# A change to a kernel

A Trainium2 kernel in Tile for eight cores. Each change is traced through the code before it is run; then its result is given, and at the end why.

## The inputs

From the reference program:

~~~python
kernel_name = 'mk_seq_postln_d1_jaxref_r8_0f6d5a'
~~~

The reference program's inputs, by name, type and shape, before any split over the cores:

~~~text
L0_attn_x: bfloat16 [2, 1024, 512]
L0_attn_Wq: bfloat16 [512, 512]
L0_attn_Wk: bfloat16 [512, 128]
L0_attn_Wv: bfloat16 [512, 128]
L0_attn_Wo: bfloat16 [512, 512]
L0_ffn_gate_w: bfloat16 [16, 512]
L0_ffn_w_gate_up: bfloat16 [16, 256, 512]
L0_ffn_w_down: bfloat16 [16, 512, 128]
L0_ffn_shared_w_gate_up: bfloat16 [1024, 512]
L0_ffn_shared_w_down: bfloat16 [512, 512]
~~~

## The kernel

This version passes the check below.

~~~python
import numpy as np
import ml_dtypes
from contextlib import ExitStack
import concourse.bass as bass
from concourse import mybir
BF = mybir.dt.bfloat16
F16 = mybir.dt.float16
F32 = mybir.dt.float32
E = mybir.EngineType
ACTF = mybir.ActivationFunctionType
ALU = mybir.AluOpType
PSUM = bass.MemoryType.PSUM
ALL = ("core_a", "core_b", "hbm")
GROUPS = [list(range(8))]
S = 1024
PE_MASK = (0,)
D = 512
EPS = 1e-5
def input_shard_spec():
    return {
        "L0_attn_x": ("core_a", None, None),
        "L0_ffn_w_gate_up": (ALL, None, None),
        "L0_ffn_w_down": (ALL, None, None),
        "L0_ffn_shared_w_gate_up": (ALL, None),
        "L0_ffn_shared_w_down": (ALL, None),
    }
def _tables():
    inv = 1.0 / 10000.0 ** (np.arange(0, 16, 2, dtype=np.float64) / 16)
    ang = np.arange(S, dtype=np.float64)[None, :] * inv[:, None]
    cos, sin = np.cos(ang), np.sin(ang)
    tab = np.zeros((32, S), np.float64)
    for d in range(16):
        tab[d] = cos[d // 2]
        tab[16 + d] = sin[d // 2] * (1.0 if d % 2 == 0 else -1.0)
    tab = np.tile(tab, (4, 1)).astype(np.float16)
    p = np.arange(128)[:, None]
    i = np.arange(32)[None, :]
    per = []
    for c in range(4):
        keep = p <= 4 * i + c
        mask = np.concatenate([np.where(keep, 0.0, -1e30), keep], 1).astype(ml_dtypes.bfloat16).view(np.float16)
        per.append(np.concatenate([tab[:, 256 * c : 256 * c + 256], tab[:, c::4], mask], 1))
    ident = np.eye(128)
    perm = np.zeros((128, 128))
    for j in range(4):
        for d in range(16):
            perm[32 * j + d, 32 * j + d] = 1
            perm[32 * j + 16 + (d ^ 1), 32 * j + d] = 1
            perm[32 * j + (d ^ 1), 32 * j + 16 + d] = 1
            perm[32 * j + 16 + d, 32 * j + 16 + d] = 1
    cst = np.concatenate([ident, perm], 1).astype(ml_dtypes.bfloat16)
    return np.ascontiguousarray(np.stack(per)), cst
def kernel(tc, ins, outs):
    nc = tc.nc
    x, Wq, Wk, Wv, Wo = (ins["L0_attn_" + n] for n in ("x", "Wq", "Wk", "Wv", "Wo"))
    gate_w, wgu, wd, sgu, sd = (
        ins["L0_ffn_" + n] for n in ("gate_w", "w_gate_up", "w_down", "shared_w_gate_up", "shared_w_down")
    )
    out = outs[0]
    per, cst = _tables()
    per_d = nc.inline_tensor(per, name="per_c")
    cst_d = nc.inline_tensor(cst, name="cst_c")
    pid = nc.partition_id()
    c = pid % 4
    ab = pid // 4
    with ExitStack() as st:
        const = st.enter_context(tc.tile_pool(name="const", bufs=1))
        att = st.enter_context(tc.tile_pool(name="att", bufs=1))
        early = st.enter_context(tc.tile_pool(name="early", bufs=1))
        first_cm = tc.tile_pool(name="first", bufs=1, reuse_waits="tile")
        first = first_cm.__enter__()
        misc = st.enter_context(tc.tile_pool(name="misc", bufs=2, space=PSUM))
        ybank = st.enter_context(tc.tile_pool(name="ybank", bufs=1, space=PSUM))
        start_cm = tc.tile_pool(name="start", bufs=5, space=PSUM, reuse_waits="tile")
        startp = start_cm.__enter__()
        st.enter_context(tc.manual_schedule(engines={E.PE, E.Pool, E.DVE, E.Activation}))
        def mt(shape, dt=F32):
            return misc.tile(shape, dt, tag="m", name="m")
        def ps_tile(shape, dt=F32):
            return startp.tile(shape, dt, tag="p", name="p")
        kg = [const.tile([128, 8, 256], F16, name=f"kg{G}") for G in range(2)]
        vg = const.tile([128, 8, 256], F16, name="vg")
        gs = const.tile([128, 8, 768], BF, name="gs")
        ge = [const.tile([128, 8, 1536], BF, name=f"ge{e}") for e in range(2)]
        every = [const.tile([128, 8, D], BF, name="ev0")] + [
            const.tile([128, 8, D // 2], BF, name=f"ev{h}") for h in (1, 2)
        ]
        shared = [kg[0], vg, kg[1], gs, *ge, *every]
        cc = st.enter_context(
            tc.collective(replica_groups=GROUPS, shared_outs=[t[:] for t in shared], sems=9)
        )
        def allgather(n, src):
            dst = shared[n]
            inc = cc.remote_dma_broadcast_einops(
                dst[:], src, remote_sem=cc.sems[n], repeat="R p f -> S p R f"
            )
            cc.wait_inc(cc.sems[n], inc, acquire=[dst[:]])
        cs = const.tile([128, 256], BF, name="cs")
        nc.scalar.dma_start(out=cs[:], in_=cst_d[:, :])
        ident, perm = cs[:, 0:128], cs[:, 128:256]
        wk = first.tile([128, 4, 128], BF, name="wk")
        nc.scalar.dma_start(out=wk[:], in_=Wk[:, :].rearrange("(k p) n -> p k n", p=128))
        xk = first.tile([128, 2, D], BF, name="xk")
        nc.sync.dma_start(
            out=xk[:], in_=x[0, :, :].rearrange("(c b p) h -> c p b h", c=4, p=128)[bass.ds(c, 1)].squeeze(0)
        )
        wv = first.tile([128, 4, 128], BF, name="wv")
        nc.sync.dma_start(out=wv[:], in_=Wv[:, :].rearrange("(k p) n -> p k n", p=128))
        pc = const.tile([128, 576], F16, name="pc")
        nc.sync.dma_start(out=pc[:], in_=per_d[:, :, :][bass.ds(c, 1)].squeeze(0))
        m01 = pc[:, 544:576].bitcast(BF)
        tk, tq, mk = pc[:, 0:256], pc[:, 256:512], pc[:, 512:544].bitcast(BF)
        wq = first.tile([128, 4, 512], BF, name="wq")
        nc.sync.dma_start(out=wq[:], in_=Wq[:, :].rearrange("(k p) n -> p k n", p=128))
        xo = const.tile([128, 2, D], BF, name="xo")
        nc.sync.dma_start(
            out=xo[:], in_=x[0, :, :].rearrange("(t p c) h -> c p t h", c=4, p=128)[bass.ds(c, 1)].squeeze(0)
        )
        sgu_n = early.tile([128, D], BF, name="sgu_n")
        nc.sync.dma_start(out=sgu_n[:], in_=sgu[:, :])
        sd_n = early.tile([64, D], BF, name="sd_n")
        nc.sync.dma_start(out=sd_n[:], in_=sd[:, :])
        zz = const.tile([128, 512], BF, name="zz")
        nc.vector.memset(zz[:], 0.0)
        pw = const.tile([128, 1], F32, name="pw")
        nc.gpsimd.memset(pw[:], -0.5)
        vaug = const.tile([128, 8, 8, 32], F16, name="vaug")
        nc.gpsimd.memset(vaug[:], 1.0)
        KT = [att.tile([128, 4, S], F16, name=f"KT{G}") for G in range(2)]
        QT = [att.tile([128, 4, 256], F16, name=f"QT{G}") for G in range(2)]
        ptz = {off: att.tile([128, 16, 128], BF, name=f"ptz{off}") for off in (32, 64, 96)}
        for G in range(2):
            nc.vector.memset(KT[G][:].rearrange("p j k -> p (j k)").bitcast(F32), 0.0)
        for off in ptz:
            nc.gpsimd.memset(ptz[off][:, :, 0:off], 0.0)
        idf = const.tile([128, 128], F32, name="idf")
        nc.vector.tensor_copy(idf[:], ident)
        ident16 = const.tile([128, 128], F16, name="ident16")
        nc.vector.tensor_copy(ident16[:], ident)
        def spin(n, alloc=ps_tile, w=256):
            ps = alloc([128, 512])
            for _ in range(n):
                nc.tensor.matmul(ps[:, 0:w], zz[:, 0:128], zz[:, 0:w], start=True, stop=True)
        spin(9, w=512)
        wkd = first.tile([128, 32, 2, 16], BF, name="wkd")
        wqd = first.tile([128, 32, 2, 16, 4], BF, name="wqd")
        wkd_v = wkd[:].rearrange("p (k G j) s d -> p k G (j s d)", k=4, G=2)
        wqd_v = wqd[:].rearrange("p (k G j) s d e -> p k G e (j s d)", k=4, G=2)
        for s_, eng in ((0, nc.vector.tensor_copy), (1, nc.scalar.copy)):
            eng(wkd[:, :, s_, :], wk[:].rearrange("p k (g d) -> p (k g) d", d=16))
        wqd_g = wqd[:].rearrange("p (k G j) s d e -> p G s k j d e", k=4, G=2)
        wq_g = wq[:].rearrange("p k (G j e d) -> p G k j d e", G=2, j=4, e=4)
        def dup_q(eng, G, s_):
            for k in range(4):
                eng(wqd_g[:, G, s_, k], wq_g[:, G, k])
        def xposes(dst, src):
            for b, eng in ((0, nc.vector.tensor_copy), (1, nc.scalar.copy)):
                ps = ps_tile([128, 4, 128], BF)
                for k in range(4):
                    nc.tensor.transpose(ps[:, k, :], src[:, b, 128 * k : 128 * k + 128], ident)
                eng(dst[:, :, 128 * b : 128 * b + 128], ps[:])
        xkT = first.tile([128, 4, 256], BF, name="xkT")
        xposes(xkT, xk)
        spin(4)
        kab = first.tile([128, 2, 256], F16, name="kab")
        for G in range(2):
            ps = ps_tile([128, 256])
            for k in range(4):
                nc.tensor.matmul(ps[:], wkd_v[:, k, G], xkT[:, k, :], start=k == 0, stop=k == 3)
            nc.vector.tensor_mul(kab[:, G], ps[:], tk)
        psv = ps_tile([128, 2, 128])
        for b in range(2):
            for k in range(4):
                nc.tensor.matmul(
                    psv[:, b, :], xkT[:, k, 128 * b : 128 * b + 128], wv[:, k, :], start=k == 0, stop=k == 3
                )
        km = [first.tile([128, 256], F16, name=f"km{G}") for G in range(2)]
        vm = first.tile([128, 256], F16, name="vm")
        for G, eng in ((0, nc.vector.tensor_copy), (1, nc.scalar.copy)):
            ps = ps_tile([128, 256])
            nc.tensor.matmul(ps[:], perm, kab[:, G], start=True, stop=True)
            if G == 1:
                nc.scalar.copy(vm[:], psv[:].rearrange("p b n -> p (b n)"))
            eng(km[G][:], ps[:])
        allgather(0, km[0][:])
        allgather(1, vm[:])
        allgather(2, km[1][:])
        dup_q(nc.vector.tensor_copy, 0, 0)
        dup_q(nc.scalar.copy, 0, 1)
        xoT = first.tile([128, 4, 256], BF, name="xoT")
        spin(8)
        xposes(xoT, xo)
        dup_q(nc.vector.tensor_copy, 1, 0)
        dup_q(nc.scalar.copy, 1, 1)
        gu_n = early.tile([128, 4, D], BF, name="gu_n")
        nc.scalar.dma_start(out=gu_n[:], in_=wgu[:, :, :].rearrange("e (b p) h -> p (e b) h", p=128))
        wd_n = early.tile([128, 8, 128], BF, name="wd_n")
        nc.scalar.dma_start(out=wd_n[:], in_=wd[:, :, :].rearrange("e (b p) i -> p (e b) i", p=128))
        gw_n = early.tile([16, D], BF, name="gw_n")
        nc.scalar.dma_start(out=gw_n[:], in_=gate_w[:, :])
        wo = const.tile([128, 4, D], BF, name="wo")
        nc.scalar.dma_start(out=wo[:], in_=Wo[:, :].rearrange("(k p) n -> p k n", p=128))
        def keys(G, eng, js):
            src = kg[G][:].rearrange("p (a r) f -> p a r f", a=2)
            for j in js:
                rows = slice(32 * j, 32 * j + 32)
                eng(
                    KT[G][rows, j, :].rearrange("p (r t) -> p r t", r=4),
                    src[rows, bass.ds(ab, 1)].squeeze(1),
                )
        def queries(G, alloc):
            for e2 in range(2):
                ps = alloc([128, 2, 256])
                for e in range(2):
                    for k in range(4):
                        nc.tensor.matmul(
                            ps[:, e, :], wqd_v[:, k, G, 2 * e2 + e], xoT[:, k, :], start=k == 0, stop=k == 3
                        )
                    if e == 0:
                        yield
                nc.vector.tensor_mul(
                    QT[G][:, 2 * e2 : 2 * e2 + 2, :], ps[:], tq.unsqueeze(1).to_broadcast([128, 2, 256])
                )
                yield
        keys(0, nc.vector.tensor_copy, (0, 1))
        keys(0, nc.gpsimd.tensor_copy, (2,))
        keys(0, nc.scalar.copy, (3,))
        for _ in queries(0, ps_tile):
            pass
        vgb = vg[:].rearrange("p (a r) f -> p a r f", a=2)[:, bass.ds(ab, 1)].squeeze(1)
        vgb = vgb.rearrange("p r (b g d) -> p (r b) g d", b=2, g=8)
        nc.vector.tensor_copy(vaug[:, :, :, 0:16], vgb)
        me = [early.tile([128, 1536], BF, name=f"me{e}") for e in range(2)]
        gT = const.tile([128, 4, 16], F32, name="gT")
        def expert_chunks():
            ms = early.tile([128, 768], BF, name="ms")
            ps = mt([128, 768], BF)
            for k in range(4):
                nc.tensor.transpose(ps[:, 128 * k : 128 * k + 128], sgu_n[:, 128 * k : 128 * k + 128], ident)
            for s in range(4):
                nc.tensor.transpose(
                    ps[:, 512 + 64 * s : 576 + 64 * s], sd_n[:, 128 * s : 128 * s + 128], ident[0:64, 0:64]
                )
            nc.vector.tensor_copy(ms[:], ps[:])
            allgather(3, ms[:])
            yield
            for e in range(2):
                ps = mt([128, 4, 2, 128], BF)
                for k in range(4):
                    for b in range(2):
                        nc.tensor.transpose(ps[:, k, b, :], gu_n[:, 2 * e + b, 128 * k : 128 * k + 128], ident)
                    if k == 1:
                        yield
                nc.vector.tensor_copy(me[e][:, 0:1024], ps[:].rearrange("p k b i -> p (k b i)"))
                yield
                ps = mt([128, 512], BF)
                for b in range(4):
                    nc.tensor.transpose(ps[:, 128 * b : 128 * b + 128], wd_n[:, 4 * e + b, :], ident)
                nc.vector.tensor_copy(me[e][:, 1024:1536], ps[:])
                allgather(4 + e, me[e][:])
                yield
            ps = mt([128, 4, 16], BF)
            for k in range(4):
                nc.tensor.transpose(ps[:, k, :], gw_n[:, 128 * k : 128 * k + 128], ident[0:16, 0:16])
            nc.vector.tensor_copy(gT[:], ps[:])
            yield
        sgu_g = gs[:, :, 0:512].rearrange("p r (k i) -> p r k i", k=4)
        sd_g = gs[:, :, 512:768].rearrange("p r (s h) -> p s r h", s=4)
        gu_g = [g[:, :, 0:1024].rearrange("p r (k i) -> p r k i", k=4) for g in ge]
        wd_g = [g[:, :, 1024:1536] for g in ge]
        start_cm.__exit__(None, None, None)
        def units(half):
            if half == 0:
                return [(half, G, kbs) for G in range(2) for kbs in ((0,), (1,), (2, 3))]
            return [(half, G, kbs) for G in range(2) for kbs in ((0,), (1,), (2,), (3,), (4,), (5,), (6, 7))]
        on = [att.tile([128, 2, 16, 16], F16, name=f"on{h}") for h in range(2)]
        class Attn:
            def __init__(self, spool, pvpool):
                self.spool, self.pvpool = spool, pvpool
                self.pts = {}
            @staticmethod
            def geom(u):
                half, G, kbs = u
                pos = 0
                for kb in kbs:
                    off = max(0, 32 * kb - 128 * half)
                    yield kb, off, 128 - off, 32 * kb >= 128 * half, pos
                    pos += 4 * (128 - off)
            def scores(self, u, jp):
                half, G, kbs = u
                sp = self.spool.tile([128, 2, 512], F32, name="sp")
                def cols(a, pos, n):
                    return sp[:, a, pos : pos + 4 * n].rearrange("p (e n) -> p e n", e=4)
                blocks = list(self.geom(u))
                for a in range(2):
                    todo = [(kb, off, n, diag, pos, m) for m in (0, 1) for kb, off, n, diag, pos in blocks if not m or (diag and half in PE_MASK)]
                    for x_, (kb, off, n, diag, pos, m) in enumerate(todo):
                        flags = dict(start=x_ == 0, stop=x_ == len(todo) - 1)
                        if m:
                            nc.tensor.matmul(
                                cols(a, pos, n)[:, :, 0:32], ident, mk.unsqueeze(1).to_broadcast([128, 4, 32]), **flags
                            )
                        else:
                            nc.tensor.matmul(
                                cols(a, pos, n),
                                KT[G][:, 2 * jp + a, 128 * kb : 128 * kb + 128],
                                QT[G][:, :, 128 * half + off : 128 * half + 128],
                                **flags,
                            )
                for kb, off, n, diag, pos in self.geom(u):
                    w = pos + 4 * n
                    if jp == 0:
                        self.pts[u, kb] = ptz[off] if off else att.tile([128, 16, 128], BF, name="pt", tag="pt", bufs=3)
                    nc.scalar.activation(
                        self.pts[u, kb][:, 8 * jp : 8 * jp + 8, off:128].rearrange("p (a e) n -> p a e n", a=2),
                        sp[:, :, pos:w].rearrange("p a (e n) -> p a e n", e=4),
                        ACTF.Exp,
                        scale=0.25,
                    )
            def values(self, u):
                half, G, kbs = u
                if kbs[0] == 0:
                    self.pv = self.pvpool.tile([128, 16, 32], F32, name="pv")
                last = kbs[-1] == (3 if half == 0 else 7)
                for kb, off, n, diag, pos in self.geom(u):
                    pt = self.pts[u, kb]
                    if diag and half not in PE_MASK:
                        d = pt[:, :, off : off + 32]
                        nc.vector.tensor_mul(d, d, m01.unsqueeze(1).to_broadcast([128, 16, 32]))
                    for j in range(4):
                        for e in range(4):
                            nc.tensor.matmul(
                                self.pv[:, 4 * j + e, 0:17],
                                pt[:, 4 * j + e, :],
                                vaug[:, kb, 4 * G + j, 0:17],
                                start=kb == 0 and j == 0 and e == 0,
                                stop=last and kb == kbs[-1] and j == 3 and e == 3,
                            )
                if last:
                    rs = att.tile([128, 16], F32, name="rs", bufs=2)
                    nc.vector.reciprocal(rs[:], self.pv[:, :, 16])
                    nc.vector.tensor_mul(
                        on[half][:, G], self.pv[:, :, 0:16], rs[:].unsqueeze(2).to_broadcast([128, 16, 16])
                    )
        def layernorm(dst, src, lo=0, hi=None):
            stt = work.tile([128, 6], F32, name="stt")
            nc.vector.bn_stats(stt[:], src)
            mv = work.tile([128, 2], F32, name="mv")
            nc.vector.bn_aggr(mv[:], stt[:])
            rstd = work.tile([128, 1], F32, name="rstd")
            nc.gpsimd.tensor_scalar_add(rstd[:], mv[:, 1:2], EPS)
            nc.gpsimd.tensor_tensor(rstd[:], rstd[:], pw[:], ALU.pow)
            def apply():
                for d, s in zip(dst, [src] if len(dst) == 1 else [src[:, 0:256], src[:, 256:512]]):
                    nc.vector.tensor_scalar(d, s, mv[:, 0:1], rstd[:], ALU.subtract, ALU.mult)
            return apply
        class Post:
            def __init__(self, half, alloc):
                self.half, self.alloc = half, alloc
            def flip(self):
                of = on[self.half][:].rearrange("p G h d -> p (G h d)")
                ps = self.alloc([128, 4, 128], F16)
                idh = ident16[:]
                for k in range(4):
                    nc.tensor.transpose(ps[:, k, :], of[:, 128 * k : 128 * k + 128], idh)
                oT = work.tile([128, 4, 128], F16, name="oT")
                (nc.scalar.copy if self.half else nc.vector.tensor_copy)(oT[:], ps[:])
                self.oT = oT
            def proj(self):
                ps = self.alloc([128, 512], F32)
                for k in range(4):
                    nc.tensor.matmul(ps[:], self.oT[:, k, :], wo[:, k, :], start=k == 0, stop=k == 3)
                r = work.tile([128, 512], F32, name="r", tag="r")
                nc.vector.tensor_add(r[:], ps[:], xo[:, self.half, :])
                self.x1 = work.tile([128, 512], F32, name="x1")
                self.ln = layernorm([self.x1[:]], r[:])
            def xT(self):
                ps = self.alloc([128, 4, 128], F32)
                for k in range(4):
                    nc.tensor.transpose(ps[:, k, :], self.x1[:, 128 * k : 128 * k + 128], idf[:])
                self.x1T = work.tile([128, 4, 128], F16, name="x1T")
                x1Tf = self.x1Tf = work.tile([128, 4, 128], F32, name="x1Tf", bufs=1)
                if self.half:
                    nc.scalar.copy(self.x1T[:], ps[:])
                    nc.vector.tensor_copy(x1Tf[:], ps[:])
                else:
                    nc.vector.tensor_copy(x1Tf[:], ps[:])
                    nc.vector.tensor_copy(self.x1T[:], x1Tf[:])
            def route(self):
                lg = self.alloc([128, 16], F32)
                for k in range(4):
                    nc.tensor.matmul(lg[:], self.x1Tf[:, k, :], gT[:, k, :], start=k == 0, stop=k == 3)
                l = work.tile([128, 16], F32, name="l")
                nc.vector.tensor_copy(l[:], lg[:])
                m8 = work.tile([128, 8], F32, name="m8")
                nc.vector.max(m8[:], l[:])
                nm = work.tile([128, 1], F32, name="nm")
                nc.vector.tensor_scalar_mul(nm[:], m8[:, 0:1], -1.0)
                p = work.tile([128, 16], F32, name="p")
                nc.scalar.activation(p[:], l[:], ACTF.Exp, bias=nm[:])
                self.rt = l, m8, p
            def route2(self):
                l, m8, p = self.rt
                pm = work.tile([128, 16], F32, name="pm")
                den = work.tile([128, 1], F32, name="den")
                nc.vector.scalar_tensor_tensor(
                    pm[:], l[:], m8[:, 1:2], p[:], ALU.is_ge, ALU.mult, accum_out=den[:]
                )
                rd = work.tile([128, 1], F32, name="rd")
                nc.vector.reciprocal(rd[:], den[:])
                self.cb = work.tile([128, 16], BF, name="cb")
                nc.vector.tensor_scalar(self.cb[:], pm[:], rd[:], 0.5, ALU.mult, ALU.mult)
            def cT(self):
                ps = self.alloc([16, 128], BF)
                nc.tensor.transpose(ps[:], self.cb[:], ident)
                self.cbT = work.tile([16, 128], BF, name="cbT")
                nc.vector.tensor_copy(self.cbT[:], ps[:])
                self.cw = work.tile([128, 2, 8, 128], BF, name="cw")
            def cwb(self, q):
                ps = self.alloc([128, 4, 128], F32)
                for i in range(4):
                    e = 2 * (4 * (q % 2) + i) + q // 2
                    nc.tensor.matmul(ps[:, i, :], ident[0:16, e : e + 1].to_broadcast([16, 128]), self.cbT[:], start=True, stop=True)
                (nc.scalar.copy if self.half else nc.vector.tensor_copy)(self.cw[:, q // 2, 4 * (q % 2) : 4 * (q % 2) + 4, :], ps[:])
        class Ffn:
            def __init__(self, post, gpool, ypool):
                self.post, self.gpool, self.ypool = post, gpool, ypool
                self.gu = []
                self.deep = False
            def gate_up(self, batch, which, q):
                if q == 0:
                    self.gu = self.gu[:which] + [self.gpool()]
                dst = self.gu[which]
                for k in range(4):
                    if batch == 0:
                        lw = sgu_g[:, 4 * which + q, k, :]
                    else:
                        lw = gu_g[(batch - 1) // 2][:, 4 * ((batch - 1) % 2) + q, k, 128 * which : 128 * which + 128]
                    nc.tensor.matmul(
                        dst[:, 128 * q : 128 * q + 128], lw, self.post.x1T[:, k, :], start=k == 0, stop=k == 3
                    )
                if which == 1 and q == 1:
                    self.s2 = work.tile([128, 512], BF, name="s2")
                    nc.vector.scalar_tensor_tensor(self.s2[:], self.th[:], 1.0, self.gu[0], ALU.add, ALU.mult)
                    if batch:
                        b = batch - 1
                        cwv = self.post.cw[:, b // 2, 4 * (b % 2) : 4 * (b % 2) + 4, :]
                        s3 = work.tile([128, 512], BF, name="s3")
                        nc.vector.tensor_mul(s3[:], self.s2[:], cwv.rearrange("p e t -> p (e t)"))
                        self.s2 = s3
                if q < 3:
                    return
                if which == 0:
                    th = work.tile([128, 512], BF, name="th")
                    nc.scalar.activation(th[:], dst, ACTF.Tanh, scale=0.5)
                    self.th = th
                    return
                a = work.tile([128, 4, 128], BF, name="a")
                af = a[:].rearrange("p e t -> p (e t)")
                if batch == 0:
                    nc.vector.scalar_tensor_tensor(af, self.s2[:], 0.5, dst, ALU.mult, ALU.mult)
                else:
                    for h in (0, 1) if batch == 4 and self.post.half else (slice(0, 512),):
                        h = slice(256 * h, 256 * h + 256) if isinstance(h, int) else h
                        nc.vector.tensor_mul(af[:, h], self.s2[:, h], dst[:, h])
                self.a = a
            def down(self, batch, q, a):
                if batch == 0:
                    if q == 0:
                        self.y = self.ypool()
                    rhs = sd_g[:, q]
                else:
                    b = batch - 1
                    rhs = wd_g[b // 2][:, 4 * (b % 2) + q, :]
                nc.tensor.matmul(
                    self.y, a[:, q, :], rhs, start=batch == 0 and q == 0, stop=batch == 4 and q == 3
                )
            def chunks(self):
                prev = None
                for batch in range(6):
                    g = [("g", batch, 0, q) for q in range(4)] if batch < 5 else []
                    u = [("g", batch, 1, q) for q in range(4)] if batch < 5 else []
                    pa = prev
                    dn = [("d", batch - 1, q, pa) for q in range(4)] if pa is not None else []
                    ch = g + u + dn if self.deep else g + dn + u
                    for i, t in enumerate(ch):
                        if t[0] == "g":
                            self.gate_up(*t[1:])
                        else:
                            self.down(*t[1:])
                        yield
                    prev = self.a
            def finish(self, pieces):
                r2 = work.tile([128, 512], F32, name="r2", tag="r")
                nc.vector.tensor_add(r2[:], self.y, self.post.x1[:])
                fin = work.tile([128, 512], BF, name="fin")
                w = 512 // len(pieces)
                parts = [fin[:, w * i : w * i + w] for i in range(len(pieces))]
                layernorm(parts, r2[:])()
                half = self.post.half
                for i, (n, part) in enumerate(zip(pieces, parts)):
                    allgather(n, part)
                for i, n in enumerate(pieces):
                    for b in range(2):
                        nc.sync.dma_start(
                            out=out[b, 512 * half : 512 * half + 512, w * i : w * i + w].rearrange(
                                "(p c) h -> p c h", c=4
                            ),
                            in_=shared[n][:, 4 * b : 4 * b + 4, :],
                        )
        def take(gen, n):
            for _ in range(n):
                if next(gen, "end") == "end":
                    return False
            return True
        def yalloc(shape, dt=F32):
            return ybank.tile(shape, dt, tag="y", name="y")
        post = [Post(0, mt), Post(1, None)]
        def ytile():
            return ybank.tile([128, 512], F32, tag="y", name="y")[:]
        fA = Ffn(post[0], lambda: mt([128, 512])[:], ytile)
        pa = post[0]
        def ffn_a():
            pa.alloc = yalloc
            fA.deep = True
            yield from fA.chunks()
        seq = units(0) + units(1)
        n_a = len(units(0))
        ex = expert_chunks()
        fill = ffn_a()
        with tc.tile_pool(name="spool", bufs=2, space=PSUM, reuse_waits="tile") as spool, tc.tile_pool(
            name="pvpool", bufs=1, space=PSUM, reuse_waits="tile"
        ) as pvpool:
            at = Attn(spool, pvpool)
            at.scores(seq[0], 0)
            at.scores(seq[0], 1)
            q1 = queries(1, mt)
            take(q1, 2)
            at.scores(seq[1], 0)
            keys(1, nc.gpsimd.tensor_copy, range(4))
            side = [pa.route, pa.route2, pa.cT] + [lambda q=q: pa.cwb(q) for q in range(4)]
            for i, u in enumerate(seq):
                if i + 1 < len(seq):
                    at.scores(seq[i + 1], 1)
                at.values(u)
                if i + 2 < len(seq):
                    at.scores(seq[i + 2], 0)
                if i == 0:
                    take(q1, 3)
                    first_cm.__exit__(None, None, None)
                    work = st.enter_context(tc.tile_pool(name="work", bufs=2, reuse_waits="tile"))
                elif i <= 5:
                    take(ex, (1, 2, 1, 0, 1)[i - 1])
                elif i == 6:
                    take(ex, 1)
                    pa.flip()
                elif i == 7:
                    take(ex, 1)
                    pa.proj()
                elif i == 8:
                    take(ex, 2)
                elif i == 9:
                    pa.ln()
                    pa.xT()
                else:
                    if i > 10 and side:
                        side.pop(0)()
                    take(fill, 2)
        with tc.tile_pool(name="xpool", bufs=5, space=PSUM, reuse_waits="tile") as xpool:
            def xt(shape, dt=F32):
                return xpool.tile(shape, dt, tag="x", name="x")
            p = post[1]
            p.alloc = xt
            fA.gpool, fA.deep = (lambda: xt([128, 512])[:]), True
            fB = Ffn(p, fA.gpool, ytile)
            fB.deep = True
            gB = fB.chunks()
            def rest():
                while take(fill, 1):
                    yield
                for _ in range(8):
                    take(gB, 1)
                    yield
            r = rest()
            for f, n in (
                (p.flip, 3),
                (p.proj, 9),
                (lambda: p.ln(), 4),
                (p.xT, 5),
                (p.route, 6),
                (p.route2, 4),
                (p.cT, 3),
                (lambda: p.cwb(0), 2),
                (lambda: p.cwb(1), 2),
                (lambda: p.cwb(2), 2),
                (lambda: p.cwb(3), 0),
            ):
                f()
                take(r, n)
            while take(r, 1):
                pass
            fA.finish([6])
            for _ in gB:
                pass
            fB.finish([7, 8])
~~~

## The check

Each version is built for the chip and then run in the instruction-level simulator with its race detector on. The run must end, and the outputs must be finite and agree with the reference within bounds. A version can fail by a data race, a semaphore race, a deadlock, NaN or inf, wrong values, a read of memory that it has not written, or a refusal by the build. The simulator fills memory that was never written with NaN and refuses most reads of bytes that still belong to an earlier tile. Tile gives a tile its slot at its first write; tiles of one tag take their slots in the order in which the code first writes them, while other ready work may be reordered; a deadlock over slots is found when the kernel is built. The race detector takes semaphore waits and drains, with what follows from them, as order. Queue order serves between TensorE's matmuls and transposes, except in the row-tile case below; on another engine it does not order a compute instruction's write after an earlier compute instruction's read, whatever the distance. It also counts as data races, when nothing orders them, two engines on one PSUM bank and 32-partition quadrant, reads included; two matmuls from different row tiles of one tiling mode into one bank and quadrant; and two Pool instructions in which different Q7 cores both read or both write the same 16 partitions, the cores being counted from each operand's start partition. A wait on an engine's compute instruction covers its earlier compute instructions. Most reads of SBUF or PSUM bytes last written under another tensor's name are refused, padding included.

## Change 1, to the kernel above

~~~diff
--- before.py
+++ after.py
@@ -3,6 +3,7 @@
 from contextlib import ExitStack
 import concourse.bass as bass
 from concourse import mybir
+AX = mybir.AxisListType.X
 BF = mybir.dt.bfloat16
 F16 = mybir.dt.float16
 F32 = mybir.dt.float32
@@ -13,9 +14,11 @@
 ALL = ("core_a", "core_b", "hbm")
 GROUPS = [list(range(8))]
 S = 1024
-PE_MASK = (0,)
 D = 512
 EPS = 1e-5
+QK_SCALE = 0.125
+EXP_SCALE = 0.25 / QK_SCALE**2
+MAX_SCORE = 80.0
 def input_shard_spec():
     return {
         "L0_attn_x": ("core_a", None, None),
@@ -32,13 +35,12 @@
     for d in range(16):
         tab[d] = cos[d // 2]
         tab[16 + d] = sin[d // 2] * (1.0 if d % 2 == 0 else -1.0)
-    tab = np.tile(tab, (4, 1)).astype(np.float16)
+    tab = (np.tile(tab, (4, 1)) * QK_SCALE).astype(np.float16)
     p = np.arange(128)[:, None]
     i = np.arange(32)[None, :]
     per = []
     for c in range(4):
-        keep = p <= 4 * i + c
-        mask = np.concatenate([np.where(keep, 0.0, -1e30), keep], 1).astype(ml_dtypes.bfloat16).view(np.float16)
+        mask = np.where(p <= 4 * i + c, 0.0, -1e30).astype(ml_dtypes.bfloat16).view(np.float16)
         per.append(np.concatenate([tab[:, 256 * c : 256 * c + 256], tab[:, c::4], mask], 1))
     ident = np.eye(128)
     perm = np.zeros((128, 128))
@@ -48,7 +50,8 @@
             perm[32 * j + 16 + (d ^ 1), 32 * j + d] = 1
             perm[32 * j + (d ^ 1), 32 * j + 16 + d] = 1
             perm[32 * j + 16 + d, 32 * j + 16 + d] = 1
-    cst = np.concatenate([ident, perm], 1).astype(ml_dtypes.bfloat16)
+    groups = np.repeat(np.eye(4), 32, 0)
+    cst = np.concatenate([ident, perm, groups], 1).astype(ml_dtypes.bfloat16)
     return np.ascontiguousarray(np.stack(per)), cst
 def kernel(tc, ins, outs):
     nc = tc.nc
@@ -95,9 +98,9 @@
                 dst[:], src, remote_sem=cc.sems[n], repeat="R p f -> S p R f"
             )
             cc.wait_inc(cc.sems[n], inc, acquire=[dst[:]])
-        cs = const.tile([128, 256], BF, name="cs")
+        cs = const.tile([128, 260], BF, name="cs")
         nc.scalar.dma_start(out=cs[:], in_=cst_d[:, :])
-        ident, perm = cs[:, 0:128], cs[:, 128:256]
+        ident, perm, groups = cs[:, 0:128], cs[:, 128:256], cs[:, 256:260]
         wk = first.tile([128, 4, 128], BF, name="wk")
         nc.scalar.dma_start(out=wk[:], in_=Wk[:, :].rearrange("(k p) n -> p k n", p=128))
         xk = first.tile([128, 2, D], BF, name="xk")
@@ -106,9 +109,8 @@
         )
         wv = first.tile([128, 4, 128], BF, name="wv")
         nc.sync.dma_start(out=wv[:], in_=Wv[:, :].rearrange("(k p) n -> p k n", p=128))
-        pc = const.tile([128, 576], F16, name="pc")
+        pc = const.tile([128, 544], F16, name="pc")
         nc.sync.dma_start(out=pc[:], in_=per_d[:, :, :][bass.ds(c, 1)].squeeze(0))
-        m01 = pc[:, 544:576].bitcast(BF)
         tk, tq, mk = pc[:, 0:256], pc[:, 256:512], pc[:, 512:544].bitcast(BF)
         wq = first.tile([128, 4, 512], BF, name="wq")
         nc.sync.dma_start(out=wq[:], in_=Wq[:, :].rearrange("(k p) n -> p k n", p=128))
@@ -293,7 +295,7 @@
                     return sp[:, a, pos : pos + 4 * n].rearrange("p (e n) -> p e n", e=4)
                 blocks = list(self.geom(u))
                 for a in range(2):
-                    todo = [(kb, off, n, diag, pos, m) for m in (0, 1) for kb, off, n, diag, pos in blocks if not m or (diag and half in PE_MASK)]
+                    todo = [(kb, off, n, diag, pos, m) for m in (0, 1) for kb, off, n, diag, pos in blocks if diag or not m]
                     for x_, (kb, off, n, diag, pos, m) in enumerate(todo):
                         flags = dict(start=x_ == 0, stop=x_ == len(todo) - 1)
                         if m:
@@ -315,7 +317,7 @@
                         self.pts[u, kb][:, 8 * jp : 8 * jp + 8, off:128].rearrange("p (a e) n -> p a e n", a=2),
                         sp[:, :, pos:w].rearrange("p a (e n) -> p a e n", e=4),
                         ACTF.Exp,
-                        scale=0.25,
+                        scale=EXP_SCALE,
                     )
             def values(self, u):
                 half, G, kbs = u
@@ -324,9 +326,6 @@
                 last = kbs[-1] == (3 if half == 0 else 7)
                 for kb, off, n, diag, pos in self.geom(u):
                     pt = self.pts[u, kb]
-                    if diag and half not in PE_MASK:
-                        d = pt[:, :, off : off + 32]
-                        nc.vector.tensor_mul(d, d, m01.unsqueeze(1).to_broadcast([128, 16, 32]))
                     for j in range(4):
                         for e in range(4):
                             nc.tensor.matmul(
@@ -528,6 +527,90 @@
         n_a = len(units(0))
         ex = expert_chunks()
         fill = ffn_a()
+        sq = [att.tile([128, 2, S], BF, name=f"sq{G}") for G in range(2)]
+        flag = att.tile([1, 1], mybir.dt.int32, name="flag")
+        mwide = att.tile([128, 224], BF, name="mwide")
+        def squares(G):
+            q = QT[G][:].rearrange("p e q -> p (e q)")
+            nc.vector.tensor_mul(sq[G][:, 0], q, q)
+            k = kg[G][:].rearrange("p (a r) f -> p a r f", a=2)[:, bass.ds(ab, 1)].squeeze(1)
+            nc.vector.tensor_mul(sq[G][:, 1].rearrange("p (r t) -> p r t", r=4), k, k)
+        def norms():
+            ps = mt([128, 2, 16, 4])
+            for i in range(32):
+                X, G, ch = i // 16, i // 8 % 2, i % 8
+                nc.tensor.matmul(
+                    ps[:, X, i % 16, :], sq[G][:, X, 128 * ch : 128 * ch + 128], groups, start=i == 0, stop=i == 31
+                )
+            mx = att.tile([128, 2], F32, name="mx")
+            nc.vector.reduce_max(mx[:], ps[:].rearrange("p x c j -> p x (c j)"), axis=AX)
+            return mx
+        def bound(mx):
+            ps = mt([1, 2, 128])
+            for X in range(2):
+                nc.tensor.matmul(ps[:, X, :], mx[:, X : X + 1], idf[:], start=X == 0, stop=X == 1)
+            m2 = att.tile([1, 2], F32, name="m2")
+            nc.vector.reduce_max(m2[:], ps[:], axis=AX)
+            pr = att.tile([1, 1], F32, name="pr")
+            nc.vector.tensor_mul(pr[:], m2[:, 0:1], m2[:, 1:2])
+            nc.vector.tensor_single_scalar(flag[:], pr[:], (MAX_SCORE / EXP_SCALE) ** 2, ALU.is_le)
+        def exact_attention(half, alloc):
+            nc.vector.memset(mwide[:, 0:96], -1e30)
+            nc.vector.tensor_copy(mwide[:, 96:128], mk)
+            nc.vector.memset(mwide[:, 128:224], 0.0)
+            nkb = 4 if half == 0 else 8
+            for G in range(2):
+                for h in range(16):
+                    segs = []
+                    mx = att.tile([128, 2], F32, name="xm", bufs=2)
+                    for g in range(nkb // 4):
+                        ps = alloc([128, 512])
+                        segs.append(ps)
+                        diag = [kb for kb in range(4 * g, 4 * g + 4) if 32 * kb >= 128 * half]
+                        nc.tensor.matmul(
+                            ps[:],
+                            QT[G][:, h % 4, 128 * half : 128 * half + 128],
+                            KT[G][:, h // 4, 512 * g : 512 * g + 512],
+                            start=True,
+                            stop=not diag,
+                        )
+                        for kb in diag:
+                            off = 32 * kb - 128 * half
+                            nc.tensor.matmul(
+                                ps[:, 128 * (kb % 4) : 128 * (kb % 4) + 128],
+                                mwide[:, 96 - off : 224 - off],
+                                ident,
+                                start=False,
+                                stop=kb == diag[-1],
+                            )
+                        nc.vector.reduce_max(mx[:, g : g + 1], ps[:], axis=AX)
+                    if nkb == 8:
+                        nc.vector.tensor_max(mx[:, 0:1], mx[:, 0:1], mx[:, 1:2])
+                    nm = att.tile([128, 1], F32, name="xn", bufs=2)
+                    nc.vector.tensor_scalar_mul(nm[:], mx[:, 0:1], -EXP_SCALE)
+                    pt = sq[h % 2][:].rearrange("p x (k q) -> p (x k) q", q=128)
+                    pn = pt[:, 0:8].rearrange("p k q -> p (k q)")
+                    for g, ps in enumerate(segs):
+                        nc.scalar.activation(
+                            pn[:, 512 * g : 512 * g + 512], ps[:], ACTF.Exp, scale=EXP_SCALE, bias=nm[:]
+                        )
+                    for g in range(nkb // 4):
+                        ps = alloc([128, 4, 128], BF)
+                        for b in range(4):
+                            nc.tensor.transpose(ps[:, b, :], pt[:, 4 * g + b, :], ident)
+                        nc.vector.tensor_copy(pt[:, 8 + 4 * g : 12 + 4 * g, :], ps[:])
+                    ps = alloc([128, 32])
+                    for kb in range(nkb):
+                        nc.tensor.matmul(
+                            ps[:, 0:17],
+                            pt[:, 8 + kb, :],
+                            vaug[:, kb, 4 * G + h // 4, 0:17],
+                            start=kb == 0,
+                            stop=kb == nkb - 1,
+                        )
+                    rs = att.tile([128, 1], F32, name="xr", bufs=2)
+                    nc.vector.reciprocal(rs[:], ps[:, 16:17])
+                    nc.vector.tensor_scalar_mul(on[half][:, G, h, :], ps[:, 0:16], rs[:])
         with tc.tile_pool(name="spool", bufs=2, space=PSUM, reuse_waits="tile") as spool, tc.tile_pool(
             name="pvpool", bufs=1, space=PSUM, reuse_waits="tile"
         ) as pvpool:
@@ -549,10 +632,21 @@
                     take(q1, 3)
                     first_cm.__exit__(None, None, None)
                     work = st.enter_context(tc.tile_pool(name="work", bufs=2, reuse_waits="tile"))
+                    squares(0)
                 elif i <= 5:
                     take(ex, (1, 2, 1, 0, 1)[i - 1])
+                    if i == 1:
+                        squares(1)
+                    elif i == 3:
+                        mx = norms()
+                    elif i == 4:
+                        bound(mx)
+                    elif i == 5:
+                        safe = nc.values_load(flag[:], engines=[E.PE, E.Activation, E.DVE], min_val=0, max_val=1)
                 elif i == 6:
                     take(ex, 1)
+                    with tc.If(safe == 0):
+                        exact_attention(0, mt)
                     pa.flip()
                 elif i == 7:
                     take(ex, 1)
@@ -575,6 +669,8 @@
             fB = Ffn(p, fA.gpool, ytile)
             fB.deep = True
             gB = fB.chunks()
+            with tc.If(safe == 0):
+                exact_attention(1, xt)
             def rest():
                 while take(fill, 1):
                     yield
~~~

### Trace

**Step 1. Hunks in order.**
- `AX`, `QK_SCALE = 0.125`, `EXP_SCALE = 16`, `MAX_SCORE` come in; `PE_MASK` goes.
- `_tables`: cos/sin are scaled by 1/8, `mask` shrinks to 32 columns, and `groups` [128,4] joins `cst`.
- `cs` grows to 260 columns and `pc` shrinks to 544; `m01` goes.
- `scores`: the mask matmul runs for both halves, and Exp takes `EXP_SCALE`.
- `values`: the DVE multiply on the diagonal goes.
- New tiles in `att`: `sq0`, `sq1`, `flag`, `mwide`, `mx`, `m2`, `pr`, `xm`, `xn`, `xr`.
- New functions: `squares`, `norms`, `bound`, `exact_attention`, using `mt` (2 banks) or `xt` (5 banks).
- Loop: squares at i=0 and 1, norms at 3, bound at 4, `values_load` at 5, an `If` at 6, and a second `If` in `xpool`.

**Step 2. Does the scaling cancel?** `tk` multiplies K and `tq` multiplies Q, each carrying 1/8, so scores carry 1/64. `EXP_SCALE` = 0.25/0.015625 = 16, and 16/64 = 0.25. The smallest nonzero table entries near 4e-5 become F16 subnormals with error near 3e-8, which is negligible. The mask gives -1.6e31 in fp32, so exp returns 0. Values agree.

**Step 3. Widths and leftover names.** `per` is 256+256+32 = 544, equal to `pc`. `cst` is 128+128+4 = 260, equal to `cs`. `m01` and `PE_MASK` have no remaining reader.

**Step 4. Half-1 mask on PE.** For u=(1,G,(4,)): off=0, n=128, pos=0. Per `a`, the score matmul starts the bank and the mask matmul adds on `cols[:, :, 0:32]`. For (6,7): off=64 and 96, n=64 and 32, pos=0 and 256. Score kb6 starts; kb7 has no start, finds clear bits in columns 256..383 and overwrites; both masks then add. As the Trainium skill's PSUM page states, without `first_mm` a matmul adds only where the bit is set, which gives exactly this result. For (0,), `diag` is 0>=128, false, so no mask. Causality matches the deleted multiply, and `ptz` columns below off remain zero from the Pool memsets. The removed DVE instruction leaves an ACT write followed by a PE read, which Tile tracks.

**Step 5. `squares`.** QT[0] was written before the loop. `queries(1)` has four yields: two are taken before the loop, and `take(q1, 3)` at i=0 ends it, so QT[1] is whole by i=1. `kg` is read through the `bass.ds(ab, 1)` slice that `keys` already uses, after `wait_inc` with `acquire`. Shapes: [128,1024] for Q; [128,4,256] against `(r t)` = 1024 for K. Both `sq` halves are written before `norms`. Two F16 SBUF inputs, both at partition 0, BF output: legal for DVE.

**Step 6. `norms`.** i=0 gives X=0, G=0, ch=0, slot 0. i=13 gives X=0, G=1, ch=5, slot 13. i=31 gives X=1, G=1, ch=7, slot 15. All 32 four-column pieces of 512 bytes are disjoint; the one start clears the bank and the rest overwrite. `reduce_max` reads [128,2,64] and writes [128,2]. No unwritten column is read.

**Step 7. `bound`.** lhsT [128,1] fp32 and rhs [128,128] fp32 give [1,128]. X=1 goes to other columns of the bank without start, on clear bits. `m2` is [1,2]. The threshold is (80/16)² = 25 on |q'|²|k'|², i.e. a scaled score of at most 80. K rows hold the rotated key twice, so the bound is loose by √2, on the safe side. `is_le` writes 1 or 0 as int32, within `min_val=0, max_val=1`.

**Step 8. Can the two `m` slots deadlock?** `ex` yields: Y1 after the shared chunk; Y2 mid-tile, Y3, Y4 for e=0; Y5 mid-tile, Y6, Y7 for e=1. i=1 takes Y1; i=2 takes Y2 and Y3; i=3 takes Y4, then `norms`; i=4 takes none, then `bound`; i=5 stops at Y5 with one tile open; i=6 reaches Y6, whose `tensor_copy` closes it. So neither slot is pinned when the `If` begins. Inside, half 0 uses per head one score tile, one transpose tile, one value tile. The third needs the first released, and its last reader is the Exp, issued earlier. No cycle. Half 1 needs 2+2+1 of five `x` banks; the `m` tile that `fill` may hold open is not requested there.

**Step 9. `values_load` and `If`.** `flag` is written by DVE at i=4 and loaded at i=5 for PE, Activation and DVE. `exact_attention` issues only `nc.tensor`, `nc.vector` and `nc.scalar`, so each engine inside the block holds the value. The load waits on DVE work that needs only work issued earlier, so there is no circular wait. How `If` combines with `manual_schedule`, and how pool waits behave across a skipped block, is not in the printed lines.

**Step 10. Is the exact path right if taken?** At i=6, `on[0]` is complete, because unit 5 is the last of half 0; the block overwrites it and `flip` follows. Mask: out[q,key] = mwide[key, 96-off+q]. For q<off this is -1e30; for off≤q<off+32 it is `mk`; above that, 0. off=96 uses 0:128 and off=0 uses 96:224, inside 224. The row maximum is subtracted through `bias=nm`. `pt` blocks 0..7 hold probabilities and 8..15 their transposes; for nkb=4 only 8..11 are written and read. BF transposes go to a BF PSUM tile, and values use `4 * G + h // 4`, matching `values`. `sq` was last read by `norms`.

**Step 11. PSUM banks.** First phase: misc 2, y 1, spool 4, pv 1 = 8. Second: 2+1+5 = 8. Unchanged.

**Step 12. SBUF bytes per partition, 32-byte padding.**
- const: 90112 for the shared tiles + 13952 for the rest = 104064.
- att: 47232 old + 8192 `sq` + 448 `mwide` + 32 `flag` + 96 (`mx`, `m2`, `pr`) + 192 (`xm`, `xn`, `xr`) = 56192.
- early: 16896.
- Together 177152.
- With `first` (25088): 202240.
- With `work` (2×16064 + 2048 = 34176): 211328.

The SBUF page of the Trainium skill gives about 208 KiB usable, leaving about 1,500 bytes. It fits, narrowly.

**Step 13. New calls.** `tensor_max`, `tensor_single_scalar` and `values_load` are builder names that the printed code does not use elsewhere; their operands are legal in shape and memory. The scalar in `tensor_scalar_mul(..., rs[:])` is [128,1] fp32, a valid pointer scalar.

**Step 14. Weighing.** No fault was found. The riskiest new access is the conditional rewrite of `on[half]` and the PSUM slots under `tc.If(safe == 0)`; it is closed by `engines=[E.PE, E.Activation, E.DVE]` covering every engine used, and by `on[0]` being complete at i=6. The remaining doubts are the margin of about 1,500 bytes and builder behaviour around the `If`. The forecast is a pass.

Verdict before the run: it passes the check (chance of passing: 73 in 100).

### Result

The version passed the check.

## Why change 1 passed

A near version deadlocked:

~~~text
concourse.bass_interp.DeadlockException: Deadlock detected!
Tile pt_745 (needed by I-731, BassTileConditionalBlock from kernel.py::648) is waiting for a slot of tag 'pt' (without tag= or offset=, a tile's tag is its name) of pool 'att' (bufs=3); only 2 of that tag's slots are held (by pt_681, pt_724), but this control-flow block can't start until as many are free as its body uses.
If the tiles on a line above must be live at the same time, raise bufs= for their tag or give some of them another tag.
Core 0, ins I-1568, InstMatmult from kernel.py::364 deadlocked waiting for instruction I-812, InstTensorScalarPtr from kernel.py::613 to complete in instruction I-1568
[cut]
~~~

From that version to this one:

~~~diff
--- before.py
+++ after.py
@@ -589,5 +589,5 @@
                     nm = att.tile([128, 1], F32, name="xn", bufs=2)
                     nc.vector.tensor_scalar_mul(nm[:], mx[:, 0:1], -EXP_SCALE)
-                    pt = att.tile([128, 16, 128], BF, name="pt", tag="pt", bufs=3)
+                    pt = sq[h % 2][:].rearrange("p x (k q) -> p (x k) q", q=128)
                     pn = pt[:, 0:8].rearrange("p k q -> p (k q)")
                     for g, ps in enumerate(segs):
~~~

The easiest break was slot supply at the first `tc.If(safe == 0)`. The near version's message states the rule: a control-flow block "can't start until as many are free as its body uses". Such a deadlock is found when the kernel is built, so it does not depend on the arm being taken.

At i=6 the code has already issued `at.scores(seq[7], 1)` and `at.scores(seq[8], 0)` before the block. For units (1,0,(1,)) and (1,0,(2,)) `off` is 0, so each holds a `pt` slot. No other `pt` tile written by then has a reader after the block, so these are the two that the message names, pt_681 and pt_724. Their readers, `values` at i=7 and i=8, come after the block. With `bufs=3` one slot is free, and a body that takes `tag="pt"` for every head uses more than that one. The block waits for slots that only later code frees. The I-1568 and I-812 line is likely a consequence.

The passing line `pt = sq[h % 2][:].rearrange(...)` requests no slot: `sq` was placed at i=0 and i=1 and last read by `norms`. The body's other tags are free at its start. `mwide`, which gets its slot at its first write there, and `xm`, `xn` and `xr` belong to `exact_attention` alone, and both `m` slots are closed because `take(ex, 1)` at i=6 reaches the `tensor_copy` into `me[1]`. At the second block no `x` tile exists yet.

On a chip. No chip run of this version is shown, and a pass in the simulator leaves that open.

The trace in hindsight. The forecast was right. Step 8 settled the `m` slots, though not the `pt` slots, by counting the `ex` yields and finding that "neither slot is pinned when the `If` begins". It did not know that the block needs its slots together at the start, nor did it mention that two `pt` slots stay held across the block; step 10 only used `sq` for `pt` as a data question. Step 9 left the behaviour of `If` under `manual_schedule` open, and step 14 rested on `engines=`, which does not govern slots. The result settles that doubt, the margin of about 1,500 bytes of step 12 and the builder calls of step 13. The printed result does not show whether the exact arm ran. Step 14 was wrong to call the slot question closed by `engines=`. Step 2 has one wrong figure: sin(355) is about 3e-5 in size, so the smallest nonzero scaled entries are near 4e-6, not 4e-5; its rounding error near 3e-8 and its conclusion stand.

To carry over. When a `tc.If` body is added between the writes and later reads of pooled tiles, count for every tag it allocates the slots still held at its start, since the message says the block needs all its slots free before it begins. Scratch that is already placed and no longer read avoids that demand.
